# A change to a kernel

A Trainium2 kernel in raw Bass. Each change is traced through the code before it is run; then its result is given, and at the end why.

## The inputs

From the reference program:

~~~python
kernel_name = 'mk_hybrid_d2_jaxref_r8_187ce4'
~~~

The reference program's inputs, by name, type and shape:

~~~text
L0_attn_a_X: float32 [4, 512, 128]
L0_attn_a_Wq: float32 [128, 1024]
L0_attn_a_Wk: float32 [128, 256]
L0_attn_a_Wv: float32 [128, 256]
L0_attn_a_Wpost: float32 [1024, 128]
L0_attn_b_Wq: float32 [128, 256]
L0_attn_b_Wk: float32 [128, 256]
L0_attn_b_Wv: float32 [128, 128]
L0_attn_b_Wo: float32 [128, 128]
L0_attn_b_lambda_q1: float32 [8]
L0_attn_b_lambda_k1: float32 [8]
L0_attn_b_lambda_q2: float32 [8]
L0_attn_b_lambda_k2: float32 [8]
L0_attn_b_gamma: float32 [128]
L0_attn_b_beta: float32 [128]
L0_ffn_W_r: float32 [128, 128]
L0_ffn_W_k: float32 [128, 128]
L0_ffn_W_v: float32 [128, 128]
L0_ffn_mu_r: float32 [128]
L0_ffn_mu_k: float32 [128]
L1_attn_a_cpe1_w: float32 [128, 1, 3]
L1_attn_a_cpe1_b: float32 [128]
L1_attn_a_norm1_g: float32 [128]
L1_attn_a_norm1_b: float32 [128]
L1_attn_a_in_w: float32 [128, 128]
L1_attn_a_in_b: float32 [128]
L1_attn_a_actp_w: float32 [128, 128]
L1_attn_a_actp_b: float32 [128]
L1_attn_a_dwc_w: float32 [128, 1, 3]
L1_attn_a_dwc_b: float32 [128]
L1_attn_a_qk_w: float32 [128, 256]
L1_attn_a_qk_b: float32 [256]
L1_attn_a_lepe_w: float32 [128, 1, 3]
L1_attn_a_lepe_b: float32 [128]
L1_attn_a_out_w: float32 [128, 128]
L1_attn_a_out_b: float32 [128]
L1_attn_a_cpe2_w: float32 [128, 1, 3]
L1_attn_a_cpe2_b: float32 [128]
L1_attn_a_norm2_g: float32 [128]
L1_attn_a_norm2_b: float32 [128]
L1_attn_a_fc1_w: float32 [128, 512]
L1_attn_a_fc1_b: float32 [512]
L1_attn_a_fc2_w: float32 [512, 128]
L1_attn_a_fc2_b: float32 [128]
L1_attn_b_wq_w: float32 [128, 128]
L1_attn_b_wq_b: float32 [128]
L1_attn_b_wk_w: float32 [128, 128]
L1_attn_b_wk_b: float32 [128]
L1_attn_b_wv_w: float32 [128, 128]
L1_attn_b_wv_b: float32 [128]
L1_attn_b_wo_w: float32 [128, 128]
L1_attn_b_wo_b: float32 [128]
L1_ffn_w_router: float32 [128, 8]
L1_ffn_w_gating: float32 [128, 8]
L1_ffn_w_gate: float32 [8, 128, 512]
L1_ffn_w_up: float32 [8, 128, 512]
L1_ffn_w_down: float32 [8, 512, 128]
~~~

## The kernel

This version passes the check below. Parts that the changes do not touch are left out, as marked.

~~~python
from contextlib import ExitStack
import numpy as np
import concourse.bass as bass
from concourse import mybir
P = 128
C = 128
B = 4
T = 512
N = B * T
NT = N // P
TPC = T // P
HH = 4
D8 = 8
DA = 64
NE = 8
FF = 512
FB = FF // P
UNITS = HH * TPC
LEAD_A = 3
PAIRS = UNITS // 2
ROWS6 = 6 * D8
# ... lines 22 to 28 left out
W_COLS = [
# ... lines 30 to 34 left out
    ("e_route", 16), ("lam", 4 * D8),
# ... lines 36 to 44 left out
LAMBDA_INIT = 0.8 - 0.6 * float(np.exp(-0.3 * 11))
def offsets(cols):
    at, out = 0, {}
    for name, n in cols:
# ... lines 49 to 51 left out
def build(nc, wide_w, x_in, wts, cst, vec, moe_w, stack_const, stack_n, ident_bf, out):
    wofs, wn = offsets(W_COLS)
    kofs, kn = offsets(K_COLS)
    with ExitStack() as ctx:
        def sb(name, shape, dt=F32):
            return ctx.enter_context(nc.sbuf_tensor(name, shape, dt))
# ... lines 58 to 62 left out
        def dram(name, shape, dt):
            return nc.dram_tensor(name, shape, dt, kind="Internal").ap()
        a_rec = dram("a_rec", (HH, T), F32)
        n_q = dram("n_q", (6, 32, 2, D8, 2, T), BF16)
        n_k = dram("n_k", (6, 32, 2, D8, 2, T), BF16)
# ... lines 68 to 76 left out
        pbuf = sb("pbuf", [P, 8, T])
        parts_out = sb("parts_out", [P, 4, 3, T], BF16)
        arena = sb("arena", [P, 6 * N])
# ... lines 80 to 87 left out
        onorm = std[:, 0:2 * T].rearrange("p (s t) -> p s t", s=2)
# ... lines 89 to 98 left out
        ps = ctx.enter_context(nc.psum_tensor("ps", [P, 8, T], F32))
        def w(name, a=0, n=None):
            o, full = wofs[name]
            return wsb[:, o + a:o + a + (full - a if n is None else n)]
# ... lines 103 to 114 left out
        def expert(kind, e, f, part):
            at = (kind * NE + e) * FF + f * P
            return moe_parts[:, at:at + P, part]
        def bf_view(at, n):
            return arena[:, at:at + n // 2].bitcast(BF16)
        st_a = [bf_view(1024 * i, 2048).rearrange("p (h t) -> p h t", h=HH) for i in range(3)]
        st_b = [bf_view(3072 + 1024 * i, 2048).rearrange("p (h t) -> p h t", h=HH) for i in range(3)]
        qs = [bf_view(512 * i, 1024).rearrange("p (a t) -> p a t", a=2) for i in range(4)]
        ks = [bf_view(2048 + 512 * i, 1024).rearrange("p (a t) -> p a t", a=2) for i in range(4)]
        vn = [arena[:, 4096 + 512 * i:4096 + 512 * (i + 1)].rearrange("p (k h n) -> p k h n", k=TPC, h=HH)
# ... lines 125 to 130 stand in the diff
        pflat = pbuf[:, :, :].rearrange("p s t -> p (s t)")
        pb = [pflat[:, 0:N], pflat[:, N:2 * N]]
        kc = [bf_view(6144 + 1280 * i, 2560).rearrange("p (h t) -> p h t", h=HH + 1) for i in range(3)]
        ka = [bf_view(9984 + 256 * i, 512) for i in range(3)]
        va_home = parts_out[:, :, :, :].rearrange("p a b t -> p (a b t)").bitcast(F32)
# ... lines 136 to 139 left out
        wide_q = [arena[:, 10752 + 512 * g:10752 + 512 * (g + 1)] for g in range(3)] + [va_home[:, 2304:2816]]
# ... lines 141 to 145 left out
        bankA = [ps[:, c, :] for c in range(4)]
        bankB = [ps[:, 4 + c, :] for c in range(4)]
        score = [ps[:, i, :] for i in range(2)]
        tscore = [ps[:, 2 + i, :] for i in range(2)]
        o_bank = [ps[:, 4 + i, :] for i in range(2)]
        n_o, n_x = ps[:, 6, :], ps[:, 7, :]
# ... lines 152 to 160 left out
        def ln_pe(pe, i, src, src_ready=None):
            for c in range(B):
                if src_ready:
                    pe.wait_ge(sem(src_ready), c + 1)
                nc.tensor.matmul(bankA[c], k("mean"), ch(src, c), start=True, stop=True).then_inc(sem("ln_mean"), 1)
            for c in range(B):
                pe.wait_ge(sem("ln_sq"), B * i + c + 1)
                for j in range(TPC):
                    last = nc.tensor.matmul(bankB[c][:, j:j + 1], sq[:, c * T + j * P:c * T + (j + 1) * P],
                                            k("mean")[:, 0:1], start=True, stop=True)
                last.then_inc(sem("ln_var"), 1)
            for c in range(B):
                pe.wait_ge(sem("ln_rec"), B * i + c + 1)
                for j in range(TPC):
                    t = TPC * c + j
                    last = nc.tensor.matmul(bankB[c][:, j * P:(j + 1) * P], rdev[:, t:t + 1].broadcast_to([P, P]),
                                            k("ident"), start=True, stop=True)
                last.then_inc(sem("ln_bc"), 1)
        def ln_act(act, i, dst):
# ... lines 180 to 182 left out
            for c in range(B):
                act.wait_ge(sem("ln_var"), B * i + c + 1)
                nc.scalar.activation(dev[:, TPC * c:TPC * (c + 1)], bankB[c][:, 0:TPC], ACT.Sqrt, bias=v("eps")) \
                    .then_inc(sem("ln_std"), 1)
        def ln_dve(dve, i, src, dst, g=None, b=None):
            for c in range(B):
                dve.wait_ge(sem("ln_mean"), B * i + c + 1)
                nc.vector.tensor_tensor(ch(dst, c), ch(src, c), bankA[c], ALU.subtract).then_inc(sem("ln_cent"), 1)
# ... lines 191 to 194 left out
            for c in range(B):
                dve.wait_ge(sem("ln_bc"), B * i + c + 1)
                last = nc.vector.tensor_tensor(ch(dst, c), ch(dst, c), bankB[c], ALU.mult)
                if g:
                    link(dve, last)
                    last = nc.vector.tensor_scalar(ch(dst, c), ch(dst, c), v(g), v(b), ALU.mult, ALU.add)
                last.then_inc(sem("ln_out"), 1)
        def conv_dve(dve, dst, src, c, center, left, right, bias):
            d, s = ch(dst, c), ch(src, c)
            link(dve, nc.vector.tensor_scalar(d, s, v(center), v(bias), ALU.mult, ALU.add))
# ... lines 205 to 220 left out
        def load_pe(pe):
            pe.wait_ge(sem("x_loaded"), 16)
            pe.wait_ge(sem("const_loaded"), 48)
            for t in range(NT):
                nc.tensor.transpose(ps[:, t // TPC, (t % TPC) * P:(t % TPC + 1) * P], x_tok[:, t, :],
                                    k("ident")).then_inc(sem("x_turned"), 1)
        def load_act(act):
            for c in range(B):
                act.wait_ge(sem("x_turned"), TPC * (c + 1))
                nc.scalar.activation(ch(x, c), bankA[c], ACT.Copy).then_inc(sem("x_set"), 1)
# ... lines 231 to 233 left out
        def v_half(g):
            b, half = g // HH + 1, g % HH - 1
            return (b, half) if b < B and half in (0, 1) else None
        def spare_jobs():
# ... lines 238 to 243 left out
            for g in range(NGA):
# ... lines 245 to 252 left out
                if g >= 1:
                    yield ("project", g - 1, 0)
            yield ("project", NGA - 1, 0)
        jobs = list(spare_jobs())
        spare = {job: (n % 2, n // 2, jobs[n - 2] if n >= 2 else None) for n, job in enumerate(jobs)}
        spare_bank = [ps[:, 6, :], ps[:, 7, :]]
        def a_pe(pe):
            def take(*job):
# ... lines 261 to 269 left out
                if before and before[0] == "project":
# ... lines 271 to 278 left out
            def project_v(b, half):
                bank, done = take("v", b, half)
                for j in range(2):
                    t = b * TPC + 2 * half + j
                    last = nc.tensor.matmul(bank[:, j * HH * DA:(j + 1) * HH * DA], xn[:, t * P:(t + 1) * P],
                                            w("a_wv"), start=True, stop=True)
                last.then_inc(done, 1)
            def turn_shift(g):
                bank, done = take("turn", g, 0)
                pe.wait_ge(sem("a_shift"), g + 1)
                for i in range(TPC):
                    last = nc.tensor.matmul(bank[:, i * P:(i + 1) * P], shift_a[:, i, :], identb[:, :],
                                            start=True, stop=True)
                last.then_inc(done, 1)
            def project_out(g):
                bank, done = take("project", g, 0)
                pe.wait_ge(sem("a_norm"), HH * (g + 1))
                for pair in range(2):
                    last = nc.tensor.matmul(bank, w("a_wpost", ((g % HH) * 2 + pair) * P, P), onorm[:, pair, :],
                                            start=(pair == 0), stop=(pair == 1))
                last.then_inc(done, 1)
            def pass1(g, u):
                m, h, i = g % 3, u // TPC, u % TPC
                q = slice(i * P, (i + 1) * P)
                if u == 0:
                    pe.wait_ge(sem("a_kset"), g + 1)
                if i == 0:
                    pe.wait_ge(sem("a_qlo"), HH * g + h + 1)
                n = UNITS * g + u
                if n >= 2:
                    pe.wait_ge(sem("a_max"), n - 1)
                nc.tensor.matmul(score[u % 2], st_a[m][:, h, q], ka[m], start=True, stop=False)
                nc.tensor.matmul(score[u % 2], st_b[m][0:DA + NSH, h, q], kc[m][0:DA + NSH, HH, :], start=False,
                                 stop=True).then_inc(sem("a_s"), 1)
            def values(n):
                g, u = n // UNITS, n % UNITS
                m, h, i = g % 3, u // TPC, u % TPC
                if u == 0:
                    pe.wait_ge(sem("a_vset"), g + 1)
                pe.wait_ge(sem("a_rest"), n + 1)
                if i == 0 and n // TPC >= 2:
                    pe.wait_ge(sem("a_oset"), n // TPC - 1)
                o = DA if h % 2 == 0 else 0
                v_parts, p_cut = parts(va[m][:, i, o:o + P]), parts(pbuf[:, u % 4, :])[:, :, 1]
                nc.tensor.matmul(o_bank[h % 2], v_parts[:, :, 1], p_cut, start=(i == 0), stop=False)
                nc.tensor.matmul(o_bank[h % 2], v_parts[:, :, 0], p_cut, start=False, stop=False)
                nc.tensor.matmul(o_bank[h % 2], v_parts[:, :, 1], p_low[:, u % 4, :], start=False,
                                 stop=(i == TPC - 1)).then_inc(sem("a_av"), 1)
# ... lines 327 to 378 left out
        def a_act(act):
            def job(*which):
                bank, n, _ = spare[which]
                act.wait_ge(sem(f"a_job{bank}"), n + 1)
                return spare_bank[bank]
            def high_k(g):
                bank = job("k", g, 0)
                nc.scalar.activation(ka[g % 3], bank, ACT.Copy).then_inc(sem("a_khi"), 1)
            def high_q(g, h):
                bank = job("q", g, h)
                nc.scalar.activation(st_a[g % 3][:, h, :], bank, ACT.Copy).then_inc(sem("a_qhi"), 1)
            def set_v(b, half):
# ... lines 391 to 393 left out
                nc.scalar.activation(
                    v_wide[:, b % 2, :, 2 * half:2 * half + 2, :].rearrange("p g t d -> p t g d"),
                    bank.rearrange("p (t g d) -> p t g d", t=2, g=HH), ACT.Copy).then_inc(sem("a_vwide"), 1)
# ... lines 397 to 400 left out
            def copy_out(g, h):
# ... lines 402 to 404 left out
                nc.scalar.activation(osum_a[g % 2][:, h, :], o_bank[h % 2], ACT.Copy).then_inc(sem("a_oset"), 1)
# ... lines 406 to 448 left out
        def a_dve(dve):
            def job(*which):
                bank, n, _ = spare[which]
# ... lines 452 to 457 left out
            def negate(g):
                dve.wait_ge(sem("a_max"), UNITS * (g + 1))
                m3 = mx[:, :].rearrange("p (i h) -> p i h", i=TPC)
                if g >= 1:
                    bank, n, _ = spare[("turn", g - 1, 0)]
                    dve.wait_ge(sem(f"a_job{bank}"), n + 1)
                nc.vector.tensor_scalar(shift_a[:, :, 0:HH], m3, -1.0, None, ALU.mult).then_inc(sem("a_shift_hi"), 1)
                dve.wait_ge(sem("a_shift_hi"), g + 1)
                nc.vector.scalar_tensor_tensor(shift_a[:, :, HH:NSH], m3, -1.0, shift_a[:, :, 0:HH], ALU.mult,
                                               ALU.subtract).then_inc(sem("a_shift"), 1)
                dve.wait_ge(sem("a_shift"), g + 1)
            def low_k(g):
# ... lines 470 to 472 left out
                nc.vector.tensor_tensor(ka[g % 3][r], bank[r], ka[g % 3][r], ALU.subtract).then_inc(sem("a_klo"), 1)
# ... lines 474 to 477 left out
            def low_q(g, h):
                bank = job("q", g, h)
                dve.wait_ge(sem("a_qhi"), HH * g + h + 1)
                nc.vector.tensor_tensor(st_b[g % 3][0:DA, h, :], bank[0:DA], st_a[g % 3][0:DA, h, :], ALU.subtract) \
                    .then_inc(sem("a_qlo"), 1)
            def add(g):
                bank = job("project", g, 0)
# ... lines 485 to 490 left out
            def norm(g, h):
                pair, j = h // 2, h % 2
                if g >= 1:
                    bank, n, _ = spare[("project", g - 1, 0)]
                    dve.wait_ge(sem(f"a_job{bank}"), n + 1)
                dve.wait_ge(sem("a_invgot"), 32 * (g + 1))
                r = slice(DA * j, DA * j + DA)
                nc.vector.tensor_tensor(onorm[r, pair, :], osum_a[g % 2][r, h, :], inv[r, pair, :], ALU.mult) \
# ... lines 499 to 511 left out
            negate(0)
            for n in range(UNITS, UNITS + LEAD_A):
                row_max(n)
            for g in range(NGA):
                for u in range(UNITS):
                    ahead = UNITS * (g + 1) + u + LEAD_A
                    if ahead < UNITS * NGA:
                        row_max(ahead)
                        if ahead % UNITS == UNITS - 1:
                            negate(g + 1)
# ... lines 522 to 540 left out
        def a_pool(pool):
# ... lines 542 to 547 left out
            def split_v(g):
# ... lines 549 to 556 left out
                nc.gpsimd.tensor_tensor(v_cut[:, :, :, 0], va_high, v_cut[:, :, :, 1], ALU.subtract) \
# ... lines 558 to 561 left out
            for g in range(NGA):
                for u in range(UNITS):
# ... lines 564 to 567 left out
                    nc.gpsimd.tensor_tensor(p_low[:, u % 4, :], pbuf[:, u % 4, :], parts(pbuf[:, u % 4, :])[:, :, 1],
                                            ALU.subtract).then_inc(sem("a_rest"), 1)
                    if u % 4 == 3:
                        at = (g * TPC + u // 4) * share
                        nc.gpsimd.tensor_tensor(moe_parts[:, at:at + share, 0], moe_flat[:, at:at + share],
                                                moe_parts[:, at:at + share, 1], ALU.subtract) \
# ... lines 574 to 594 left out
        class Narrow:
            def __init__(self, n, ln, tensors, groups_per_batch, heads, bias, masked, before):
                self.n, self.ln, self.tensors, self.gpb = n, ln, tensors, groups_per_batch
                self.heads, self.bias, self.masked = heads, bias, masked
                self.ng = B * groups_per_batch
                self.before = before
                self.units = PAIRS * self.ng
                self.np = 2 * tensors * B
                self.dmas = 6 if masked else 4
                self.fills = [("d", n) for n in range(2 * PAIRS)]
                for n in range(self.units):
                    self.fills.append(("a", n))
                    if n + 2 * PAIRS < self.units:
                        self.fills.append(("d", n + 2 * PAIRS))
                self.place = {fill: f for f, fill in enumerate(self.fills)}
            def s(self, name):
                return sem(f"n_{name}")
            def at(self, name, count):
                e = self.before
                if e is None or name in ("mask", "maskput"):
                    return count
                if name[:3] == "put":
                    return 96 + count
                if name[:3] == "got":
                    return 16 * e.dmas * (e.ng // 4) + count
                whole = {"ones": 1, "rows": 256, "vproj": B, "vset": B, "add": B, "proj": e.np, "hi": e.np,
                         "rest": e.np, "mid": e.np, "lo": e.np, "s": e.units, "max": e.units, "t": e.units,
                         "exp": e.units, "av": TPC * e.ng, "gath": 8 * e.ng, "recput": 8 * e.ng,
                         "recgot": 8 * e.ng, "shput": 32 * e.ng, "shdram": 16 * e.ng, "oset": e.ng // 2,
                         "rec": e.ng // 2, "norm": e.ng // 2, "pr": e.ng // 2}
                return whole.get(name, e.ng) + count
            def slot(self, kind, n):
                f = self.place[kind, n] % 3
                return ps[:, 2 * f:2 * f + 2, :]
# ... lines 629 to 634 stand in the diff
            def jobs(self):
                which = []
                for b in range(B):
                    which += [("tile", idx) for idx in range(2 * self.tensors * b, 2 * self.tensors * (b + 1))]
                    which.append(("values", b))
                first = 2 * self.tensors + 1
                return [(kind, k, j if j < first else 6 + (j - first) % 2, which[j - 2] if j >= first + 2 else None)
                        for j, (kind, k) in enumerate(which)]
            def proj_pe(self, pe, jobs):
                for kind, k, bank, before in jobs:
                    b = k if kind == "values" else self.tile(k)[0]
                    pe.wait_ge(sem("ln_out"), B * self.ln + max(b + 1, bank - 3))
                    if before:
                        done = "vset" if before[0] == "values" else "rest"
                        pe.wait_ge(self.s(done), self.at(done, before[1] + 1))
                    if kind == "tile":
                        _, side, tj = self.tile(k)
                        nc.tensor.matmul(ps[:, bank, :], w(f"{self.n}_w{side}", tj * P, P), ch(xn, b), start=True,
                                         stop=True).then_inc(self.s("proj"), 1)
                    else:
                        for i in range(TPC):
                            t = TPC * b + i
                            last = nc.tensor.matmul(ps[:, bank, i * C:(i + 1) * C], xn[:, t * P:(t + 1) * P],
                                                    w(f"{self.n}_wv"), start=True, stop=True)
                        last.then_inc(self.s("vproj"), 1)
            def proj_act(self, act):
                ln_act(act, self.ln, xn)
                if not self.masked:
                    act.wait_ge(sem("lam_dot"), 1)
# ... lines 664 to 670 stand in the diff
                        continue
                    act.wait_ge(self.s("proj"), self.at("proj", idx + 1))
# ... lines 673 to 679 stand in the diff
                middle(self.np - 1)
            def before_dve(self, dve):
                if not self.masked:
                    lam = w("lam").rearrange("p (a d) -> p a d", a=4)
                    link(dve, nc.vector.tensor_tensor(small[:, 0:2 * D8].rearrange("p (a d) -> p a d", a=2),
                                                      lam[:, 0:2, :], lam[:, 2:4, :], ALU.mult))
                    nc.vector.reduce_sum(small[:, 16:18], small[:, 0:2 * D8].rearrange("p (a d) -> p a d", a=2), AX.X) \
                        .then_inc(sem("lam_dot"), 1)
                ln_dve(dve, self.ln, x, xn)
                if self.masked:
# ... lines 690 to 692 left out
            def proj_dve(self, dve, jobs):
                for kind, k, bank, _ in jobs:
                    if kind == "tile":
                        dve.wait_ge(self.s("hi"), self.at("hi", k + 1))
                        if k >= 3:
# ... lines 698 to 704 stand in the diff
                        dst = v_narrow[:, TPC * k:TPC * (k + 1), :]
                        src = ps[:, bank, :].rearrange("p (i n) -> p i n", i=TPC)
                        if self.masked:
                            nc.vector.tensor_tensor(dst, src, w("c_vb").unsqueeze(1).broadcast_to([P, TPC, C]),
                                                    ALU.add).then_inc(self.s("vset"), 1)
                        else:
                            nc.vector.tensor_copy(dst, src).then_inc(self.s("vset"), 1)
            def scale_dve(self, dve):
                dve.wait_ge(sem("lam_exp"), 1)
                link(dve, nc.vector.tensor_tensor(small[:, 20:21], small[:, 18:19], small[:, 19:20], ALU.subtract))
# ... lines 715 to 720 left out
            def store(self, sp, idx):
                b, kind, tj = self.tile(idx)
                g = self.gpb * b + HH * tj
                dst = (n_q if kind == "q" else n_k)[:, g:g + HH].rearrange("a g j d p t -> a (g j d p) t")
                blocks = ((slice(0, 3), 0), (slice(4, 6), 1), (slice(3, 4), 2)) if kind == "q" else \
# ... lines 726 to 732 stand in the diff
            def load(self, sp, g):
                m, b, tj = g % 4, g // self.gpb, g % self.gpb // HH
                got = self.s(f"got{m}")
                if g >= 4:
                    sp.wait_ge(self.s("t"), self.at("t", PAIRS * (g - 3)))
                sp.wait_ge(self.s(f"put{b}{tj}"), self.at(f"put{b}{tj}", 96))
                for j in range(2):
                    r = slice(64 * j, 64 * j + ROWS6)
                    sp.dma_start(qs[m][r, :, :], n_q[:, g, j].rearrange("a d p t -> a d (p t)")).then_inc(got, 16)
                    sp.dma_start(ks[m][r, :, :], n_k[:, g, j].rearrange("a d p t -> a d (p t)")).then_inc(got, 16)
                if self.masked:
                    for j in range(2):
                        r = slice(64 * j + ROWS6, 64 * j + ROWS6 + 2)
                        sp.dma_start(ks[m][r, :, :], n_mask[b].unsqueeze(0).broadcast_to([2, 2, T])).then_inc(got, 16)
            def drop_shift(self, sp, g):
                sp.wait_ge(self.s("turned"), self.at("turned", g + 1))
                if g >= 1:
                    sp.wait_ge(self.s("shput"), self.at("shput", 32 * g))
                sp.dma_start(n_sh.rearrange("(c b q) -> b c q", b=TPC, q=32), turned).then_inc(self.s("shdram"), 16)
            def place_shift(self, sp, g):
                sp.wait_ge(self.s("shdram"), self.at("shdram", 16 * (g + 1)))
                for j in range(2):
                    r = slice(64 * j + ROWS6 + 2, 64 * j + ROWS6 + 2 + NSH)
                    sp.dma_start(qs[g % 4][r, :, :], n_sh.rearrange("(a t) -> a t", t=T).unsqueeze(1)
                                 .broadcast_to([NSH, 2, T])).then_inc(self.s("shput"), 16)
            def sp(self, sp):
                for m in range(4):
                    for j in range(2):
                        r = slice(64 * j + ROWS6, 64 * j + 64)
                        sp.dma_start(qs[m][r, :, :], stack_n[0, j]).then_inc(self.s("rows"), 16)
                        sp.dma_start(ks[m][r, :, :], stack_n[1, j]).then_inc(self.s("rows"), 16)
                if self.masked:
                    sp.wait_ge(self.s("mask"), self.at("mask", 1))
                    for p in range(2):
                        sp.dma_start(n_mask[:, p].unsqueeze(0), maskrow[0:1, :].rearrange("o (b t) -> o b t", b=B)) \
                            .then_inc(self.s("maskput"), 16)
# ... lines 769 to 802 stand in the diff
                def give(q):
                    sp.wait_ge(self.s("rec"), self.at("rec", q + 1))
                    sp.dma_start(n_rec.rearrange("j (c k) -> (j c) k", k=2 * UNITS), rsum_n) \
                        .then_inc(self.s("recput"), 16)
                    sp.wait_ge(self.s("recput"), self.at("recput", 16 * (q + 1)))
# ... lines 808 to 811 left out
                for g in range(self.ng):
                    if g + 1 < self.ng:
                        self.drop_shift(sp, g + 1)
                    if g + 3 < self.ng:
# ... lines 816 to 821 stand in the diff
                gather(self.ng // 2 - 1)
                give(self.ng // 2 - 1)
            def pe(self, pe):
                def take(kind, n):
                    f = self.place[kind, n]
                    if f < 3:
                        pe.wait_ge(self.s("rest"), self.at("rest", 2 * self.tensors))
# ... lines 829 to 834 left out
                    return self.slot(kind, n)
                def pass1(n):
                    g, i, p = n // PAIRS, n % PAIRS // 2, n % 2
                    m = g % 4
                    if n % PAIRS == 0:
                        pe.wait_ge(self.s(f"got{m}"), self.at(f"got{m}", 16 * self.dmas * (g // 4 + 1)))
                    bank = take("d", n)
                    for j in range(2):
                        r = slice(64 * j, 64 * j + ROWS6 + 2)
                        last = nc.tensor.matmul(bank[:, j, :], qs[m][r, p, i * P:(i + 1) * P], ks[m][r, p, :],
                                                start=True, stop=True)
                    last.then_inc(self.s("s"), 1)
                def pass2(n):
                    g, i, p = n // PAIRS, n % PAIRS // 2, n % 2
                    m = g % 4
                    if n % PAIRS == 0:
                        pe.wait_ge(self.s("shput"), self.at("shput", 32 * (g + 1)))
                    bank = take("a", n)
                    for j in range(2):
                        r = slice(64 * j, 64 * j + ROWS6 + 2 + NSH)
                        last = nc.tensor.matmul(bank[:, j, :], ks[m][r, p, i * P:(i + 1) * P], qs[m][r, p, :],
                                                start=True, stop=True)
                    last.then_inc(self.s("t"), 1)
# ... lines 858 to 864 stand in the diff
                            pe.wait_ge(self.s("vset"), self.at("vset", B))
                        if g >= 2 and g % 2 == 0:
# ... lines 867 to 909 stand in the diff
                    if q >= 2:
                        act.wait_ge(self.s("norm"), self.at("norm", q - 1))
                    nc.scalar.activation(osum_n[:, q % 2, :], n_o, ACT.Copy).then_inc(self.s("oset"), 1)
                self.proj_act(act)
                for g in range(self.ng):
# ... lines 915 to 924 stand in the diff
                copy_out(self.ng // 2 - 1)
            def dve(self, dve):
                def row_max(n):
                    g, i, p = n // PAIRS, n % PAIRS // 2, n % 2
                    if n % PAIRS == 0 and g >= 2:
# ... lines 930 to 932 left out
                    nc.vector.reduce_max(mx_n[:, g % 2, at:at + 2], self.slot("d", n), AX.X).then_inc(self.s("max"), 1)
# ... lines 934 to 941 left out
                def add(b):
                    dve.wait_ge(self.s("pr"), self.at("pr", self.gpb // 2 * (b + 1)))
                    if self.masked:
                        nc.vector.scalar_tensor_tensor(ch(x, b), n_x, v("c_ob"), ch(x, b), ALU.add, ALU.add) \
                            .then_inc(self.s("add"), 1)
                    else:
# ... lines 948 to 962 stand in the diff
                        if n < self.units:
                            row_max(n)
                        if t == 0 and g + 1 < self.ng:
                            turn(g + 1)
# ... lines 967 to 970 left out
                recip(self.ng // 2 - 1)
                add(B - 1)
            def pool(self, pool):
                def norm(q):
                    pool.wait_ge(self.s("recgot"), self.at("recgot", 16 * (q + 1)))
                    if q >= 1:
                        pool.wait_ge(self.s("pr"), self.at("pr", q))
                    nc.gpsimd.tensor_tensor(onorm[:, 0, :], osum_n[:, q % 2, :], n_inv, ALU.mult) \
                        .then_inc(self.s("norm"), 1)
                def operands(g):
                    b, gb = g // self.gpb, g % self.gpb
                    pool.wait_ge(self.s("vset"), self.at("vset", b + 1))
                    if g >= 4:
                        pool.wait_ge(self.s("av"), self.at("av", TPC * (g - 3)))
                    src = v_narrow[:, TPC * b:TPC * (b + 1), :]
                    at = 16 * (g % 2)
                    if self.masked:
                        last = nc.gpsimd.tensor_copy(
                            vn[g % 4][:, :, :, at:at + D8], src[:, :, gb * HH * D8:(gb + 1) * HH * D8]
                            .rearrange("p i (h d) -> p i h d", h=HH))
                    else:
                        for j in range(2):
                            last = nc.gpsimd.tensor_copy(
                                vn[g % 4][:, :, j:HH:2, at:at + D8], src[:, :, gb * 2 * D8:(gb + 1) * 2 * D8]
                                .rearrange("p i (h d) -> p i h d", h=2))
                    last.then_inc(self.s("vst"), 1)
                def negate(g):
                    pool.wait_ge(self.s("max"), self.at("max", PAIRS * (g + 1)))
                    if g >= 1:
                        pool.wait_ge(self.s("turned"), self.at("turned", g))
                    m3 = mx_n[:, g % 2, :].rearrange("p (i h) -> p h i", i=TPC)
                    halves = shift_n.rearrange("p (a h i) -> p a h i", a=2, h=HH)
                    nc.gpsimd.tensor_scalar(halves[:, 0], m3, -1.0, None, ALU.mult).then_inc(self.s("shift_hi"), 1)
                    pool.wait_ge(self.s("shift_hi"), self.at("shift_hi", g + 1))
                    nc.gpsimd.tensor_tensor(halves[:, 1], m3, halves[:, 0], ALU.add).then_inc(self.s("shift"), 1)
                for m in range(4):
                    at = 16 * (m % 2)
                    nc.gpsimd.memset(vn[m][:, :, :, at + D8:at + 16], 1.0)
# ... lines 1009 to 1021 stand in the diff
                        norm((g - 3) // 2)
                    if g + 2 < self.ng:
                        operands(g + 2)
                        negate(g + 2)
                norm(self.ng // 2 - 1)
# ... lines 1027 to 1072 left out
        KT = parts_out[:, :, :, :].rearrange("p a b t -> p (a b t)").bitcast(F32)[:, 0:N]
        mats = osum[:, 0, :]
        kvs = osum[:, 1, :]
        rkv = onorm[:, 0, :]
        def sub(t, c):
            return t[:, c * P:(c + 1) * P]
        def lin_pe(pe):
# ... lines 1080 to 1090 left out
            for c in range(B):
                pe.wait_ge(sem("l_km"), c + 1)
                nc.tensor.matmul(bankA[c], sub(mats, c), ch(QF, c), start=True, stop=True).then_inc(sem("l_den"), 1)
                for i in range(TPC):
                    last = nc.tensor.matmul(bankB[c][:, i * P:(i + 1) * P],
                                            KF[:, c * T + i * P:c * T + (i + 1) * P], k("ropeT"), start=True, stop=True)
                last.then_inc(sem("l_kt"), 1)
            for c in range(B):
                pe.wait_ge(sem("l_dn"), c + 1)
                for i in range(TPC):
                    last = nc.tensor.transpose(bankA[c][:, i * P:(i + 1) * P],
                                               XI[:, c * T + i * P:c * T + (i + 1) * P], k("ident"))
                last.then_inc(sem("l_vt"), 1)
            for c in range(B):
                pe.wait_ge(sem("l_vtset"), c + 1)
                for i in range(TPC):
                    last = nc.tensor.matmul(bankB[c][:, 0:P], KT[:, c * T + i * P:c * T + (i + 1) * P],
                                            TOK[:, c * T + i * P:c * T + (i + 1) * P], start=(i == 0),
                                            stop=(i == TPC - 1))
                last.then_inc(sem("l_kv"), 1)
# ... lines 1111 to 1121 left out
            def fc2(n):
                c, f = n // FB, n % FB
                pe.wait_ge(sem("l_gelu"), n + 1)
                nc.tensor.matmul(bankB[c], w("m_fc2", f * P, P), pbuf[:, n % 8, :], start=(f == 0),
# ... lines 1126 to 1138 left out
        def lin_act(act):
            ln_act(act, 5, xn)
            ln_act(act, 6, XN)
            for c in range(B):
                act.wait_ge(sem("l_in"), c + 1)
                nc.scalar.activation(ch(XIL, c), bankA[c], ACT.Identity, bias=v("in_b")).then_inc(sem("l_xil"), 1)
            for c in range(B):
                act.wait_ge(sem("l_actp"), c + 1)
                nc.scalar.activation(ch(GATE, c), bankB[c], ACT.Silu, bias=v("actp_b")).then_inc(sem("l_gate"), 1)
# ... lines 1148 to 1150 left out
            for c in range(B):
                act.wait_ge(sem("l_neg"), 2 * c + 1)
                nc.scalar.activation(ch(EQ, c), ch(EQ, c), ACT.Exp).then_inc(sem("l_exp"), 1)
                act.wait_ge(sem("l_neg"), 2 * c + 2)
                nc.scalar.activation(ch(EK, c), ch(EK, c), ACT.Exp).then_inc(sem("l_exp"), 1)
            for c in range(B):
                act.wait_ge(sem("l_den"), c + 1)
                nc.scalar.activation(ch(XIL, c), bankA[c], ACT.Identity, bias=v("tiny")).then_inc(sem("l_dn"), 1)
                act.wait_ge(sem("l_kt"), c + 1)
                nc.scalar.activation(ch(KT, c), bankB[c], ACT.Copy).then_inc(sem("l_ktset"), 1)
            for c in range(B):
                act.wait_ge(sem("l_vt"), c + 1)
                nc.scalar.activation(ch(TOK, c), bankA[c], ACT.Copy).then_inc(sem("l_vtset"), 1)
            ln_act(act, 7, XN)
            for n in range(B * FB):
# ... lines 1166 to 1168 left out
                nc.scalar.activation(pbuf[:, n % 8, :], bankA[n % 4], ACT.Gelu, bias=v(f"fc1_b{n % FB}")) \
                    .then_inc(sem("l_gelu"), 1)
        def lin_dve(dve):
# ... lines 1172 to 1182 left out
            for c in range(B):
                for bank, low, high, bias, ready in ((bankA[c], EQ, QF, "q_b", "l_q"), (bankB[c], EK, KF, "k_b", "l_k")):
                    dve.wait_ge(sem(ready), c + 1)
                    nc.vector.tensor_scalar(ch(low, c), bank, v(bias), 0.0, ALU.add, ALU.min).then_inc(sem("l_neg"), 1)
# ... lines 1187 to 1254 left out
        def moe_pe(pe, r, i):
# ... lines 1256 to 1258 left out
            for t in range(NT):
                pe.wait_ge(sem("ln_out"), B * i + t // TPC + 1)
                last = nc.tensor.matmul(ps[:, 0, t * 2 * NE:(t + 1) * 2 * NE], xn[:, t * P:(t + 1) * P], w("e_route"),
                                        start=True, stop=True)
            last.then_inc(sem("e_logit"), 1)
# ... lines 1264 to 1308 left out
        def moe_dve(dve, r, i):
# ... lines 1310 to 1314 left out
            nc.vector.tensor_tensor(route3, route3, redb, ALU.subtract).then_inc(sem("e_cent"), 1)
# ... lines 1316 to 1388 left out
        def out_act(act):
            for c in range(B):
                act.wait_ge(sem("y_turned"), TPC * (c + 1))
                nc.scalar.activation(ch(sq, c), bankA[c], ACT.Copy).then_inc(sem("y_set"), 1)
# ... lines 1393 to 1399 left out
        def _(sp):
# ... lines 1401 to 1418 left out
        def _(pool):
# ... lines 1420 to 1436 left out
        def _(act):
# ... lines 1438 to 1459 left out
        def _(dve):
# ... lines 1461 to 1481 left out
        def _(pe):
# ... lines 1483 to 1518 left out
    for part in range(2):
# ... lines 1520 to 1594 left out
~~~

## The check

Each version is built for the chip and then run in the instruction-level simulator with its race detector on. The run must end, and the outputs must be finite and agree with the reference within bounds. A version can fail by a data race, a semaphore race, a deadlock, NaN or inf, wrong values, a read of memory that it has not written, or a refusal by the build. The simulator fills memory that was never written with NaN and refuses most reads of bytes that still belong to an earlier tile.

## Change 1, to the kernel above

~~~diff
--- before.py
+++ after.py
@@ -125,6 +125,7 @@
               for i in range(4)]
         n_parts = [bf_view(6144 + 768 * i, 1536).rearrange("p (a t) -> p a t", a=3) for i in range(8)] + \
             [parts_out[:, i, :, :] for i in range(4)]
+        p_more = arena[:, 9216:11264].rearrange("p (s t) -> p s t", s=HH)
         n_rest = [std[:, T:2 * T], std[:, 3 * T:4 * T], sq[:, 3 * T:4 * T]]
         tmp = [arena[:, i * N:(i + 1) * N] for i in range(6)]
         ub = [u_buf[:, 0:N], u_buf[:, N:2 * N]]
@@ -629,6 +630,11 @@
             def tile(self, idx):
                 b, r = idx // (2 * self.tensors), idx % (2 * self.tensors)
                 return b, "qk"[r % 2], r // 2
+            def home(self, idx):
+                return (idx + 16 - self.np) % 12
+            def weights(self, g, i):
+                r = (TPC * g + i) % 3
+                return pbuf[:, HH * r:HH * (r + 1), :] if r < 2 else p_more
             def put(self, idx):
                 b, _, tj = self.tile(idx)
                 return self.s(f"put{b}{tj}")
@@ -664,7 +670,7 @@
                     nc.scalar.activation(small[:, 18:20], small[:, 16:18], ACT.Exp).then_inc(sem("lam_exp"), 1)
                 def middle(idx):
                     act.wait_ge(self.s("rest"), self.at("rest", idx + 1))
-                    nc.scalar.activation(n_parts[idx % 12][:, 1, :], n_rest[idx % 3], ACT.Copy) \
+                    nc.scalar.activation(n_parts[self.home(idx)][:, 1, :], n_rest[idx % 3], ACT.Copy) \
                         .then_inc(self.s("mid"), 1)
                 for kind, idx, bank, _ in self.jobs():
                     if kind == "values":
@@ -673,7 +679,7 @@
                     if idx >= 12:
                         act.wait_ge(self.put(idx - 12), 96)
                     bias = v(self.bias[self.tile(idx)[1]])
-                    nc.scalar.activation(n_parts[idx % 12][:, 0, :], ps[:, bank, :], ACT.Identity, bias=bias) \
+                    nc.scalar.activation(n_parts[self.home(idx)][:, 0, :], ps[:, bank, :], ACT.Identity, bias=bias) \
                         .then_inc(self.s("hi"), 1)
                     if idx >= 1:
                         middle(idx - 1)
@@ -698,7 +704,7 @@
                             dve.wait_ge(self.s("lo"), self.at("lo", k - 2))
                         _, side, tj = self.tile(k)
                         nc.vector.scalar_tensor_tensor(n_rest[k % 3], ps[:, bank, :], v(self.bias[side]),
-                                                       n_parts[k % 12][:, 0, :], ALU.add, ALU.subtract) \
+                                                       n_parts[self.home(k)][:, 0, :], ALU.add, ALU.subtract) \
                             .then_inc(self.s("rest"), 1)
                     else:
                         dve.wait_ge(self.s("vproj"), self.at("vproj", k + 1))
@@ -726,7 +732,7 @@
                     ((slice(2, 5), 0), (slice(0, 6, 5), 1), (slice(1, 2), 2))
                 for (at, part), ready in zip(blocks, ("hi", "mid", "lo")):
                     sp.wait_ge(self.s(ready), self.at(ready, idx + 1))
-                    src = n_parts[idx % 12][:, part, :]
+                    src = n_parts[self.home(idx)][:, part, :]
                     count = len(range(*at.indices(6)))
                     sp.dma_start(dst[at].rearrange("a r t -> r a t"),
                                  src.unsqueeze(1).broadcast_to([P, count, T])).then_inc(self.put(idx), 16)
@@ -769,34 +775,21 @@
                 sp.wait_ge(self.s("rows"), self.at("rows", 256))
                 if self.masked:
                     sp.wait_ge(self.s("maskput"), self.at("maskput", 32))
+                late = self.np // 2
+                for idx in range(0, 2):
+                    self.store(sp, idx)
+                self.load(sp, 0)
                 if self.tensors == 2:
-                    for idx in range(0, 4):
+                    for idx in range(2, 4):
                         self.store(sp, idx)
-                    self.load(sp, 0)
-                    self.load(sp, 1)
-                    for idx in range(4, 8):
-                        self.store(sp, idx)
-                    self.load(sp, 2)
-                    for idx in range(8, 10):
-                        self.store(sp, idx)
-                    self.drop_shift(sp, 0)
-                    for idx in range(10, 12):
-                        self.store(sp, idx)
-                    self.place_shift(sp, 0)
-                    for idx in range(12, 16):
-                        self.store(sp, idx)
-                else:
-                    for idx in range(0, 2):
-                        self.store(sp, idx)
-                    self.load(sp, 0)
-                    self.load(sp, 1)
-                    for idx in range(2, 6):
-                        self.store(sp, idx)
-                    self.drop_shift(sp, 0)
-                    for idx in range(6, 8):
-                        self.store(sp, idx)
-                    self.place_shift(sp, 0)
-                    self.load(sp, 2)
+                self.load(sp, 1)
+                for idx in range(2 * self.tensors, 3 * self.tensors):
+                    self.store(sp, idx)
+                self.drop_shift(sp, 0)
+                for idx in range(3 * self.tensors, late):
+                    self.store(sp, idx)
+                self.place_shift(sp, 0)
+                self.load(sp, 2)
                 def gather(q):
                     sp.wait_ge(self.s("oset"), self.at("oset", q + 1))
                     sp.dma_start(rsum_n, osum_n[D8:P:16, q % 2, :]).then_inc(self.s("gath"), 16)
@@ -816,6 +809,8 @@
                         self.load(sp, g + 3)
                     if g + 1 < self.ng:
                         self.place_shift(sp, g + 1)
+                    if g < self.np - late:
+                        self.store(sp, late + g)
                     if g >= 2 and g % 2 == 0:
                         gather(g // 2 - 1)
                         give(g // 2 - 1)
@@ -858,7 +853,7 @@
                 def values(g, i, half):
                     q = slice(half * T // 2, (half + 1) * T // 2)
                     pe.wait_ge(self.s("exp"), self.at("exp", PAIRS * g + 2 * i + 2))
-                    if i == 0:
+                    if i == 0 and half == 0:
                         pe.wait_ge(self.s("vst"), self.at("vst", g + 1))
                         if g == 0:
                             pe.wait_ge(self.s("rest"), self.at("rest", self.np))
@@ -867,43 +862,47 @@
                             pe.wait_ge(self.s("oset"), self.at("oset", g // 2))
                     for h in range(HH):
                         last = nc.tensor.matmul(n_o[32 * h:32 * h + 32, q], vn[g % 4][:, i, h, :],
-                                                pbuf[:, HH * (i % 2) + h, q], start=(i == 0 and g % 2 == 0 and half == 0),
+                                                self.weights(g, i)[:, h, q], start=(i == 0 and g % 2 == 0 and half == 0),
                                                 stop=(i == TPC - 1 and g % 2 == 1 and half == 1))
                     if half == 1:
                         last.then_inc(self.s("av"), 1)
-                def project(q):
+                def project(q, half):
                     per = self.gpb // 2
                     b, at = q // per, q % per
+                    cols = slice(half * T // 2, (half + 1) * T // 2)
                     pe.wait_ge(self.s("norm"), self.at("norm", q + 1))
                     if q == 0 and not self.masked:
                         pe.wait_ge(sem("lam_set"), 1)
                     if at == 0 and b >= 1:
                         pe.wait_ge(self.s("add"), self.at("add", b))
-                    nc.tensor.matmul(n_x, w(f"{self.n}_wo", at * P, P), onorm[:, 0, :], start=(at == 0),
-                                     stop=(at == per - 1)).then_inc(self.s("pr"), 1)
+                    last = nc.tensor.matmul(n_x[:, cols], w(f"{self.n}_wo", at * P, P), onorm[:, 0, cols],
+                                            start=(at == 0 and half == 0), stop=(at == per - 1 and half == 1))
+                    if half == 1:
+                        last.then_inc(self.s("pr"), 1)
                 ln_pe(pe, self.ln, x)
                 jobs = self.jobs()
-                early = 2 * (2 * self.tensors + 1)
+                early = len(jobs) - PAIRS
                 self.proj_pe(pe, jobs[:early])
                 for n in range(2 * PAIRS):
                     pass1(n)
-                    self.proj_pe(pe, jobs[early + n:early + n + 1])
+                    if n >= PAIRS:
+                        self.proj_pe(pe, [jobs[early + n - PAIRS]])
                 for g in range(self.ng):
                     for t in range(PAIRS):
                         n = PAIRS * g + t
                         pass2(n)
-                        for half in range(2):
-                            if t == 1 and g >= 1:
-                                values(g - 1, TPC - 1, half)
-                            if t in (3, 5, 7):
-                                values(g, (t - 3) // 2, half)
-                            if half == 0 and n + 2 * PAIRS < self.units:
-                                pass1(n + 2 * PAIRS)
-                        if t == 6 and g >= 3 and g % 2 == 1:
-                            project((g - 3) // 2)
+                        if n + 2 * PAIRS < self.units:
+                            pass1(n + 2 * PAIRS)
+                        if n >= 3:
+                            k = (n - 3) // 2
+                            values(k // TPC, k % TPC, (n - 3) % 2)
+                        if t in (4, 6) and g >= 3 and g % 2 == 1:
+                            project((g - 3) // 2, (t - 4) // 2)
+                for n in range(self.units, self.units + 3):
+                    k = (n - 3) // 2
+                    values(k // TPC, k % TPC, (n - 3) % 2)
                 for half in range(2):
-                    values(self.ng - 1, TPC - 1, half)
-                project(self.ng // 2 - 1)
+                    project(self.ng // 2 - 1, half)
             def act(self, act):
                 def copy_out(q):
                     act.wait_ge(self.s("av"), self.at("av", TPC * (2 * q + 2)))
@@ -915,10 +914,12 @@
                     for t in range(PAIRS):
                         n, i, p = PAIRS * g + t, t // 2, t % 2
                         act.wait_ge(self.s("t"), self.at("t", n + 1))
-                        if p == 0 and TPC * g + i >= 2:
-                            act.wait_ge(self.s("av"), self.at("av", TPC * g + i - 1))
-                        at = HH * (i % 2) + 2 * p
-                        nc.scalar.activation(pbuf[:, at:at + 2, :], self.slot("a", n), ACT.Exp, scale=D8 ** -0.5) \
+                        if n == 4 and not self.masked:
+                            act.wait_ge(self.put(4), 96)
+                            act.wait_ge(self.put(6), 96)
+                        if p == 0 and TPC * g + i >= 3:
+                            act.wait_ge(self.s("av"), self.at("av", TPC * g + i - 2))
+                        nc.scalar.activation(self.weights(g, i)[:, 2 * p:2 * p + 2, :], self.slot("a", n), ACT.Exp, scale=D8 ** -0.5) \
                             .then_inc(self.s("exp"), 1)
                         if t == 2 and g >= 2 and g % 2 == 0:
                             copy_out(g // 2 - 1)
@@ -948,15 +949,16 @@
                         nc.vector.tensor_copy(ch(acc_narrow, b), n_x).then_inc(self.s("add"), 1)
                 self.before_dve(dve)
                 jobs = self.jobs()
-                early = 2 * (2 * self.tensors + 1)
+                early = len(jobs) - PAIRS
                 self.proj_dve(dve, jobs[:early])
                 if not self.masked:
                     self.scale_dve(dve)
                 for n in range(2 * PAIRS):
                     row_max(n)
-                    self.proj_dve(dve, jobs[early + n:early + n + 1])
                     if n == PAIRS:
                         turn(0)
+                    if n >= PAIRS:
+                        self.proj_dve(dve, [jobs[early + n - PAIRS]])
                 for g in range(self.ng):
                     for t in range(PAIRS):
                         n = PAIRS * (g + 2) + t
@@ -1009,13 +1011,20 @@
                     last = nc.gpsimd.memset(vn[m][:, :, :, 16 - at:32 - at], 0.0)
                 last.then_inc(self.s("ones"), 1)
                 pool.wait_ge(self.s("ones"), self.at("ones", 1))
-                for idx in range(self.np):
+                def low(idx):
                     pool.wait_ge(self.s("mid"), self.at("mid", idx + 1))
-                    nc.gpsimd.tensor_tensor(n_parts[idx % 12][:, 2, :], n_rest[idx % 3], n_parts[idx % 12][:, 1, :],
-                                            ALU.subtract).then_inc(self.s("lo"), 1)
+                    nc.gpsimd.tensor_tensor(n_parts[self.home(idx)][:, 2, :], n_rest[idx % 3],
+                                            n_parts[self.home(idx)][:, 1, :], ALU.subtract).then_inc(self.s("lo"), 1)
+                jobs = self.jobs()
+                for kind, k, _, _ in jobs[:len(jobs) - PAIRS]:
+                    if kind == "tile":
+                        low(k)
                 operands(0)
+                negate(0)
+                for kind, k, _, _ in jobs[len(jobs) - PAIRS:]:
+                    if kind == "tile":
+                        low(k)
                 operands(1)
-                negate(0)
                 negate(1)
                 for g in range(self.ng):
                     if g >= 3 and g % 2 == 1:
~~~

### Trace

1. Hunks in order.
 - `p_more`: new view of `arena[:, 9216:11264]`.
 - `home`, `weights`: new index of `n_parts`, and a three-way rotation of exp tiles.
 - `proj_act`, `proj_dve`, `store`: `idx % 12` becomes `home`.
 - `sp`: new order of store/load/drop/place, with late stores moved into the group loop.
 - `values`: the `vst` wait only at `half == 0`, and a new rhs.
 - `project`: two column halves, `pr` on the second.
 - `pe`: `early = len(jobs) - PAIRS`, values one half per step, tail of three.
 - `act`: waits on `put(4)` and `put(6)`, and `av` distance 3.
 - `dve`: same `early`, jobs after `turn(0)`.
 - `pool`: `low` split around `operands(0)`/`negate(0)`.

2. Two shapes. The unmasked slice `gb * 2 * D8` covers C=128 with gpb 8, so tensors 2, np 16, ng 32, units 256, 20 jobs. The masked slice `gb * HH * D8` gives gpb 4, tensors 1, np 8, ng 16, units 128, 12 jobs. `at("put…")` adding 96 fits unmasked first, masked second.

3. `home`. Unmasked: idx%12, so tiles 12..15 return to 0..3. Masked: (idx+8)%12, so tiles 0..3 use 8..11 (`parts_out`) and 4..7 use 0..3. Writers and readers (act, DVE, Pool, store) all use `home`. As `n_parts` tiles, slots 8..11 were last read by unmasked stores 8..11; unmasked loads wait for every put at 96, and act runs all later exps before the masked phase. `KT` lives in `parts_out` too; how its stage is ordered against the masked phase is in lines left out.

4. Does `p_more` overwrite live tiles? `n_parts[4]` is 9216..9983, [5] 9984..10751, [6] 10752..11519; `p_more` ends at 11263, so it covers slots 4, 5 and part of 6. Unmasked, only tiles 4, 5, 6 use them. The first `p_more` write is at TPC*g+i = 2, n=4, and there `act.wait_ge(self.put(4), 96)` and `put(6)` demand six DMAs of 16 each, for tiles 4,5 and 6,7. Each store waits `hi`, `mid`, `lo`, so the engine reads are covered too. Masked tiles never use 4..6. It closes. Both those stores precede `place_shift(0)` on SP, which pass2(0) needs, so the wait cannot hang.

5. Exp rotation. With k=4g+i, act waits `av` ≥ k-2 for k≥3, the completion of tile k-3, the previous owner of k%3. PE issues values k at n=2k+3 and 2k+4, so k-3 ends at n=2k-2, before pass2(2k). Trips: n=3 gives (0, half 0), n=4 (0, half 1); n=18 gives k=7, half 1; n=255 gives k=126, half 0; the tail 256..258 gives 126/1, 127/0, 127/1. That is all 128 tiles; masked, n=130 ends at 63/1. Slices `[P,2,T]` and `[P,256]` fit, all fp32 in SBUF.

6. Do `n_o` and its copy still mesh? `copy_out(0)` at g=2, t=2 waits av 8, met by PE at n=18, whose pass1(34) needs only exps 0..17. PE's next `n_o` start, k=8 half 0 at n=19, waits `oset` ≥ 1. Act has finished exp 18 before that copy. No cycle. The `vst` and `oset` waits at half 0 cover half 1, since the Trainium skill's tensor engine page has matmuls starting and completing in program order.

7. `project` halves. The Trainium skill's PSUM page says a `first_mm` matmul clears the bits of the whole bank in the quadrants written, and a later one without it overwrites where the bit is clear. Half 0 at at=0 clears; half 1 overwrites its columns; later at adds to both. `pr` rises on half 1, so `norm(q+1)` cannot overwrite `onorm` early. `add` waits for the same `pr` count.

8. PE now meets the `norm` wait at t=4 instead of t=6. At g=3 that is n=28, after pass1(44). Pool's `norm(0)` needs `give(0)`, which SP issues in loop g=2 after `rec` 1. SP's earlier waits there (`turned` 4, `t` 16, `oset` 1) are met by n=24. DVE's `recip` trigger is in lines left out; it must come no later than after row_max(44). No printed line contradicts that.

9. Projection start, unmasked. Early jobs 0..11 hold tiles 0..9. Pool's first `low` loop ends at `low(9)`, needing `middle(9)`, which act runs after `hi(10)`. That needs job 12, issued by PE after pass1(8). Does pass1(8) wait on Pool's `negate(0)`? It needs got1, which follows stores 0..3, and max 6. Neither does. Job 12 needs `rest` of tile 8, which is early. So act runs `hi(10)` and `middle(9)`, Pool finishes `low(9)`, `operands(0)` and `negate(0)` (max 8), and DVE's `turn(0)` after row_max(8) is released. DVE then takes tile 10. No cycle.

10. Masked start: early jobs are t0, t1, v0, t2. `low(2)` needs `hi(3)`, job 4, after pass1(8); got1 needs only stores 0,1. `store(2)` comes after load(1). `store(3)` needs `middle(3)`, after `hi(4)`, job 6 at n=10; its predecessor tile 3 is converted by DVE after `turn(0)`. It closes. Late tiles: tile 6 needs lo 4, and Pool's `low(3)` follows `negate(0)`, already done.

11. Masked v0 uses bank 2, which pass1(1) (slot 1, banks 2 and 3) overwrites. With early 6, job 5 waited `rest` 3, behind v0's DVE copy. With early 4 that wait goes; the printed wait in `take` is `rest` ≥ 2 only, and got0 traces back to `rest` 2. Whether `take` also waits `vset` is in lines 829 to 834, left out. The printed branch names exactly the tiles of the first banks, so a companion for the values bank may stand there; the race is not established. Banks 4 and 5 are covered: t2 in bank 6 waits `ln_out` 3.

12. SP loop. Unmasked: `store(8+g)` for g 0..7; load 16 (at g=13) needs put20, stores 8,9 at g=0,1. Load 28 needs stores 14,15 at g=6,7. Masked: load 8 at g=5 needs stores 4,5 at g=0,1; load 12 at g=9 needs 6,7 at g=2,3. Tile 12's hi waits put(0), stored first. `load(2)` precedes pass1(16), and `turn(1)`, needed by `drop_shift(1)`, follows it. Counts on each put remain 96 a phase.

13. `low` order equals tile order over both Pool loops, so `lo` counts match `idx + 1`. `negate(1)` still follows `negate(0)` and waits `turned` 1. The n_rest rotation keeps `lo` ≥ k-2.

14. Weighing: the riskiest new access is act's write of `p_more`, closed by the two put waits at n == 4. Open items are the hidden waits in `take` (a possible data race on bank 2) and the hidden `recip` position. No printed line gives a failure; the forecast is a pass, with a race as the leading alternative.

Verdict before the run: it passes the check (chance of passing: 71 in 100).

### Result

The version passed the check. It also gave the right result on a Trainium2 chip.

## Why change 1 passed

A near version failed with a data race:

~~~text
RaceCondition: Single-core race (core 0)
WRITE(arena) without proper synchronization with prior op READ(arena) that updates n_put10 to 112, but this WRITE only waited on n_put10 >= 96. The prior op is SDMA packets on HWDGE queue of SP (qSPDynamicHW) engines 0,1,2,3,4,5,6,7,8,9,10,11,12,13,14,15 (#534 on engine 0).
Prior Instruction I-1009 :  SP DMACopy wait:S[n_hi]>=19 out=[dt.bfloat16@n_q_set+65536:[[512, 128], [524288, 3], [1, 512]]] in=[dt.bfloat16@arena_set+21504:[[24576, 128], [0, 3], [1, 512]]] queue=qSPDynamicHW mode=Copy oob_is_err=True cce_op=AluOpType.bypass single_packet=False ant_dge_precooked=True  update:S[n_put10]+=16
[cut]
~~~

From that version to this one:

~~~diff
--- before.py
+++ after.py
@@ -632,5 +632,5 @@
                 return b, "qk"[r % 2], r // 2
             def home(self, idx):
-                return (idx + 4 * (self.np - 16)) % 12
+                return (idx + 16 - self.np) % 12
             def weights(self, g, i):
                 r = (TPC * g + i) % 3
~~~

The easiest place to break is `p_more`, `arena[:, 9216:11264]`, which shares bytes with `n_parts` slots 4, 5 and 6 (from columns 9216, 9984 and 10752). In the unmasked phase `act.wait_ge(self.put(4), 96)` and `act.wait_ge(self.put(6), 96)` hold act's first write there until tiles 4 to 7 are stored. The masked phase skips those waits, so safety rests on `return (idx + 16 - self.np) % 12`: with np 8, tiles 0 to 7 take slots 8 to 11 and 0 to 3, never 4 to 6.

The near version's `(idx + 4 * (self.np - 16)) % 12` gives the same slots for np 16, but for np 8 puts tiles 0 to 3 in slots 4 to 7. Its message fits masked tile 2 in slot 6: bf16 offset 21504 is fp32 column 10752, `n_hi` 19 is 16 + 3, and `n_put10` 112 is 96 + 16. The write that waited only for 96 is likely a masked exp into `p_more`; the message is cut, and its printed part names no instruction for it. The rule comes from the code and message: a write over bytes that a DMA reads must be ordered after that read, for example by a wait for that DMA's own count.

The trace in hindsight. The forecast was right. Step 4 decided it, using the `home` map of step 3: the two `put` waits cover the unmasked phase, and "Masked tiles never use 4..6" covers the other; the near run shows that second half at work. Step 14 credits only the put waits, while the masked half rests on `home`. Steps 3, 8 and 11 rested partly on left-out lines: the order of the other users of `parts_out`, the place of `recip`, and the rest of `take`. The pass settles these for the checker: no hang from `recip`, and no race on bank 2 found in the passing version. Which line protects bank 2 is not shown.

To carry over. When a new buffer is laid over slots of a rotating pool in a class run with two settings, compute the slot map for each setting, and check that every slot under the buffer is either unused there or has its store waited for in that same phase.
